# A change to a kernel

A Trainium2 kernel in raw Bass. Each change is traced through the code before it is run; then its result is given, and at the end why.

## The inputs

The reference program's inputs, by name, type and shape:

~~~text
x: float32 [2, 1024, 256]
cond_2048: float32 [2, 512]
cond_1024: float32 [2, 256]
mask_BxS_ik0: int32 [2, 1024]
mask_BxS_ff1: float32 [2, 1024]
L0_cond_ln_g: float32 [256]
L0_cond_ln_b: float32 [256]
L0_cond_ada_w: float32 [768, 512]
L0_cond_ada_b: float32 [768]
L0_cond_in_proj_w: float32 [1024, 256]
L0_cond_conv_w: float32 [512, 4]
L0_cond_conv_b: float32 [512]
L0_cond_x_proj_w: float32 [96, 512]
L0_cond_dt_proj_w: float32 [512, 64]
L0_cond_dt_proj_b: float32 [512]
L0_cond_A_log: float32 [512, 16]
L0_cond_D_param: float32 [512]
L0_cond_out_proj_w: float32 [256, 512]
L1_cond_norm1_g: float32 [256]
L1_cond_norm1_b: float32 [256]
L1_cond_norm2_g: float32 [256]
L1_cond_norm2_b: float32 [256]
L1_cond_Wx: float32 [512, 256]
L1_cond_bx: float32 [512]
L1_cond_Wz: float32 [512, 256]
L1_cond_bz: float32 [512]
L1_cond_Wf: float32 [256, 512]
L1_cond_bf: float32 [256]
L1_cond_Wada: float32 [768, 512]
L1_cond_bada: float32 [768]
L1_cond_Wc1: float32 [512, 512]
L1_cond_bc1: float32 [512]
L1_cond_Wc2: float32 [512, 512]
L1_cond_bc2: float32 [512]
L1_cond_Wdbc1: float32 [96, 512]
L1_cond_Wdt1: float32 [512, 64]
L1_cond_bdt1: float32 [512]
L1_cond_Alog1: float32 [512, 16]
L1_cond_Dp1: float32 [512]
L1_cond_Wdbc2: float32 [96, 512]
L1_cond_Wdt2: float32 [512, 64]
L1_cond_bdt2: float32 [512]
L1_cond_Alog2: float32 [512, 16]
L1_cond_Dp2: float32 [512]
L2_cond_norm_scale: float32 [256]
L2_cond_norm_bias: float32 [256]
L2_cond_Wq: float32 [256, 256]
L2_cond_bq: float32 [256]
L2_cond_Wk: float32 [256, 256]
L2_cond_bk: float32 [256]
L2_cond_Wv: float32 [256, 256]
L2_cond_bv: float32 [256]
L2_cond_film_emb_W: float32 [512, 512]
L2_cond_film_emb_b: float32 [512]
L2_cond_film_norm_scale: float32 [256]
L2_cond_film_norm_bias: float32 [256]
L2_cond_film_out_W: float32 [256, 256]
L2_cond_film_out_b: float32 [256]
L3_cond_norm_w: float32 [256]
L3_cond_norm_b: float32 [256]
L3_cond_q_w: float32 [256, 256]
L3_cond_q_b: float32 [256]
L3_cond_k_w: float32 [256, 256]
L3_cond_k_b: float32 [256]
L3_cond_v_w: float32 [256, 256]
L3_cond_v_b: float32 [256]
L3_cond_emb_w: float32 [512, 512]
L3_cond_emb_b: float32 [512]
L3_cond_sb_norm_w: float32 [256]
L3_cond_sb_norm_b: float32 [256]
L3_cond_out_w: float32 [256, 256]
L3_cond_out_b: float32 [256]
~~~

## The kernel

This version passes the check below. Parts that the changes do not touch are left out, as marked.

~~~python
import concourse.bass as bass
import concourse.mybir as mybir
from concourse.alu_op_type import AluOpType as ALU
from contextlib import ExitStack
F32 = mybir.dt.float32
BF16 = mybir.dt.bfloat16
I32 = mybir.dt.int32
ACT = mybir.ActivationFunctionType
AX = mybir.AxisListType
P = 128
BATCH = 2
SEQ = 1024
D = 256
# ... lines 14 to 17 left out
HEADS = 16
HD = D // HEADS
# ... lines 20 to 22 left out
TT = SEQ // P
TC = 512
CHUNKS = SEQ // TC
# ... lines 26 to 46 left out
WA_Q, WA_K, WA_V, WA_O, NWA = 0, KD * D, 2 * KD * D, 3 * KD * D, 4 * KD * D
TERMS = [(0, 0), (0, 1), (1, 0), (1, 1), (0, 2), (2, 0)]
K_MAX = len(TERMS) * HD + 3
K_EXP = K_MAX + 3
MASKED = -1000000.0
# ... lines 52 to 58 stand in the diff
NEVER = -1e30
STAGES = [("ada", 0, len(ADA_PIECES[0]))]
for _b in range(BATCH):
    STAGES += [("0xT", _b, 4), ("0in", _b, 16), ("0xp", _b, 2), ("0dt", _b, 8)]
    if _b == 0:
# ... lines 64 to 89 left out
def build(nc, x, cond_t, cols_in, rows_in, ada_w, ada_b, w0, w1, wdt, w23, mask2_row, mask2_col, mask3_row, mask3_col,
          out):
    ctx = ExitStack()
    with ctx:
        def sb(name, shape, dt=F32):
            return ctx.enter_context(nc.sbuf_tensor(name, shape, dt))
        def sem(name):
            return ctx.enter_context(nc.semaphore(name))
        xt = sb("xt", [P, BATCH * TT, D])
        xn_next = sb("xn_next", [P, TT, D])
        slots = sb("slots", [P, 5, KE * SEQ])
        wl1 = sb("wl1", [P, max(NW1, 4 * TT * D)])
        wdts = sb("wdts", [RANK, 3, DI])
        wl23 = sb("wl23", [P, 2, NWA])
# ... lines 104 to 109 left out
        bcs = sb("bcs", [3 * 2 * NS, SEQ], BF16)
        ident = sb("ident", [P, P])
# ... lines 112 to 128 left out
        psum = ctx.enter_context(nc.psum_tensor("psum", [P, 8, 512], F32))
        scr_ada = nc.dram_tensor("scr_ada", [BATCH, NADA], F32)
        scr_qk = nc.dram_tensor("scr_qk", [BATCH, 2, 3, D, SEQ], BF16)
        scr_mask = nc.dram_tensor("scr_mask", [BATCH, 3, SEQ], BF16)
        scr_max = nc.dram_tensor("scr_max", [JOBS, 3, UNITS, P], BF16)
        A, B, C, E, F = range(5)
# ... lines 135 to 152 left out
        xp_out = hflat[0:XP, 0:SEQ]
        xp_late = ada[:, :, :].rearrange("p b n -> p (b n)")[0:XP, 0:SEQ]
        dt_low, bc_raw, bc_rest = xp_out[0:RANK, :], xp_out[RANK:XP, :], hflat[RANK:XP, SEQ:2 * SEQ]
        bc_hi = hflat[RANK:XP, 2 * SEQ:2 * SEQ + SEQ // 2].bitcast(BF16)
        bc_mid = hflat[RANK:XP, 2 * SEQ + SEQ // 2:3 * SEQ].bitcast(BF16)
        SCANS = [("0", 0, 0, C, False), ("0", 1, 0, C, False)]
        for b in range(BATCH):
            SCANS += [("1", b, 1, C, False), ("1", b, 2, F, True)]
# ... lines 161 to 188 left out
        ld_stack = [sem(f"ld_stack{n}") for n in range(QUADS)]
        ld_max = [sem(f"ld_max{n}") for n in range(QUADS)]
        scored, maxed = sem("scored"), sem("maxed")
        max_found, max_turned, max_read = sem("max_found"), sem("max_turned"), sem("max_read")
        max_split, max_stored = sem("max_split"), sem("max_stored")
        v3_ready, quads_clear, v_quad_ready = sem("v3_ready"), sem("quads_clear"), sem("v_quad_ready")
        shifted, exped, weighed_v = sem("shifted"), sem("exped"), sem("weighed_v")
        o_out, o_turned, inverted, normalized = sem("o_out"), sem("o_turned"), sem("inverted"), sem("normalized")
        class Layer2:
            def __init__(self, areas, scalars, head_scalars):
# ... lines 199 to 205 left out
                self.never = areas[5][:, KD * P:KD * P + SEQ]
# ... lines 207 to 211 left out
        L2 = [Layer2([slots[:, n, h * half_slot:(h + 1) * half_slot] for n, h in halves], small[:, 0:3 * KD], gain[:, :]),
# ... lines 213 to 215 left out
        def part(flat, dims, **kw):
            return flat.rearrange(dims, **kw)
        x3 = [part(wl1[:, 0:2048], "p (i d) -> p i d", i=TT), xn_next[:, :, :]]
        x3T = [part(a, "p (k t) -> p k t", k=KD) for a in (wl1[:, 2048:4096], slots[:, E, 0:2048])]
        q3T = [part(a, "p (k t) -> p k t", k=KD) for a in (wl1[:, 4096:6144], slots[:, E, 2048:4096])]
        k3T = part(wl1[:, 6144:8192], "p (k t) -> p k t", k=KD)
        v3 = [part(hflat[:, b * 2048:(b + 1) * 2048], "p (i d) -> p i d", i=TT) for b in range(BATCH)]
        rest3 = wl1[:, 0:2048]
        q_parts = [slots[:, F, n * 1024:n * 1024 + 1024].bitcast(BF16) for n in range(3)]
        k_parts = [slots[:, F, 3072:4096].bitcast(BF16), wl1[:, 2048:3072].bitcast(BF16), wl1[:, 3072:4096].bitcast(BF16)]
        stacks = [slots[:, n, :].bitcast(BF16).rearrange("p (s h t) -> p s h t", s=2, h=QH) for n in range(QUADS)]
        y3 = [part(wl1[:, b * 2048:(b + 1) * 2048], "p (i d) -> p i d", i=TT) for b in range(BATCH)]
        h3T = [part(wl1[:, a:a + 2048], "p (k t) -> p k t", k=KD) for a in (4096, 6144)]
# ... lines 229 to 235 stand in the diff
        max_parts = [shift[0:UNITS, P:P + 64].bitcast(BF16), shift[0:UNITS, P + 64:2 * P].bitcast(BF16),
                     heads[0:UNITS, 0:64].bitcast(BF16)]
        inv3 = head_scale[:, :].rearrange("p (i h) -> p i h", i=TT)
        def sync_layer2(sp):
            for b in range(BATCH):
                sp.dma_start(L2[b].mask, mask2_row[b:b + 1, :].to_broadcast([P, SEQ])).then_inc(ld_mask2, 16)
        def sync_mask3(sp):
            for b in range(BATCH):
                if b:
                    sp.wait_ge(mask_split, b)
                sp.dma_start(bc_raw, mask3_row[b:b + 1, :].to_broadcast([XP - RANK, SEQ])).then_inc(ld_mask3, 16)
# ... lines 247 to 250 left out
        def sync_layer3(sp):
# ... lines 252 to 258 left out
            def load_stack(job):
                b, quad = job // QUADS, job % QUADS
                for r, pair in enumerate(TERMS):
                    for side in range(2):
                        src = scr_qk[b, side, pair[side]].rearrange("(g h d) t -> g d h t", g=QUADS, d=HD)[quad]
                        sp.dma_start(stacks[quad][r * HD:(r + 1) * HD, side], src).then_inc(ld_stack[quad], 16)
                mask_src = scr_mask[b].rearrange("r (o t) -> r o t", o=1).to_broadcast([3, QH, SEQ])
                sp.dma_start(stacks[quad][K_MAX - 3:K_MAX, 1], mask_src).then_inc(ld_stack[quad], 16)
            def load_max(job):
# ... lines 268 to 271 left out
                quad = job % QUADS
                sp.dma_start(stacks[quad][K_MAX:K_EXP, 0], scr_max[job].rearrange("r (h i) n -> r h (i n)", i=TT)).then_inc(ld_max[quad], 16)
            store_parts(0)
            sp.wait_ge(ones_set, 1)
            for job in range(QUADS - 1):
                load_stack(job)
            store_parts(1)
            sp.wait_ge(ones_set, 2)
            load_stack(QUADS - 1)
            load_max(0)
            for job in range(JOBS):
# ... lines 283 to 289 stand in the diff
            def state(n, k):
                pool.wait_ge(c_out, cc * NS + n + 1)
                for p in range(PAIRS):
                    if c < CHUNKS - 1:
# ... lines 294 to 297 left out
                    pool.tensor_tensor(h, h, cbuf[:, k:k + 1, :].to_broadcast([P, 2, TC]), ALU.mult).then_inc(weighed, 1)
            with pool.Fori(0, NS // 2) as i:
                for k in range(2):
                    state(i * 2 + k, k)
        def pool_norms(pool, b):
            pool.wait_ge(x1_normalized, b + 1)
            pool.tensor_tensor(x1, x1, per_column(gain[:, :]), ALU.mult).then_inc(pool_step, 1)
# ... lines 305 to 307 left out
            pool.tensor_tensor(xn_next[:, :, :], xn_next[:, :, :], per_column(rows[:, R_G2:R_G2 + D]), ALU.mult).then_inc(pool_step, 1)
            pool.wait_ge(pool_step, 2 * b + 2)
            pool.tensor_tensor(xn_next[:, :, :], xn_next[:, :, :], per_column(rows[:, R_B2:R_B2 + D]), ALU.add).then_inc(xn_ready, 1)
        def pool_attention(pool):
            pool.wait_ge(x_updated, 3 * BATCH)
            pool.memset(slots[96:K_EXP, A:E, :], TWO_ONES).then_inc(ones_set, 1)
            pool.wait_ge(ones_set, 1)
            pool.wait_ge(qk_split, 2 * BATCH)
            pool.memset(slots[96:K_EXP, E:E + 1, :], TWO_ONES).then_inc(ones_set, 1)
            pool.wait_ge(ones_set, 2)
            for n in range(2):
                ins = pool.memset(v_quad[n], 0.0)
            ins.then_inc(quads_clear, 1)
            pool.wait_ge(quads_clear, 1)
            for n in range(2):
                ins = pool.memset(v_quad[n][:, :, :, HD:HD + 1], 1.0)
            ins.then_inc(quads_clear, 1)
            for job in range(JOBS):
                b, quad = job // QUADS, job % QUADS
                pool.wait_ge(v3_ready, b + 1)
# ... lines 328 to 334 stand in the diff
            w2, w3 = (wl23[:, n, :].rearrange("p (w k m) -> p w k m", w=4, k=KD) for n in range(2))
            for b in range(BATCH):
                if b:
                    pe.wait_ge(xn_ready, 2 * BATCH + b + 1)
# ... lines 339 to 343 left out
            for b in range(BATCH):
                pe.wait_ge(kn_ready, b + 1)
                g = FIRST["2k", b]
                for pair in range(TT // 2):
                    ps = bank(g)
                    for q in range(2):
                        t0 = (pair * 2 + q) * P
                        for k in range(KD):
                            last = pe.transpose(ps[:, q * D + k * P:q * D + (k + 1) * P], L2[b].kT[:, k, t0:t0 + P], ident[:, :])
                    last.then_inc(prod, 1)
                    g += 1
            for b in range(BATCH):
# ... lines 356 to 358 left out
                for k in range(KD):
                    for i in range(TT):
                        last = pe.matmul(ps[:, k * P:(k + 1) * P], L2[b].v[:, i, k * P:(k + 1) * P],
                                         L2[b].k[:, i, k * P:(k + 1) * P], start=i == 0, stop=i == TT - 1)
                last.then_inc(prod, 1)
# ... lines 364 to 366 left out
            for b in range(BATCH):
# ... lines 368 to 370 left out
                for pair in range(TT // 2):
                    ps = bank(g)
                    for q in range(2):
                        t0 = (pair * 2 + q) * P
                        for k in range(KD):
                            last = pe.matmul(ps[:, q * D + k * P:q * D + (k + 1) * P], L2[b].qT[:, k, t0:t0 + P],
                                             L2[b].outer[:, k, :], start=True, stop=True)
                    last.then_inc(prod, 1)
# ... lines 379 to 385 stand in the diff
                pe.wait_ge(evac, FIRST["3qT", b])
                project(FIRST["3qT", b], w3[:, 0], x3T[b], KD, KD)
# ... lines 388 to 475 stand in the diff
                pe.wait_ge(h_ready, n * BATCH + b + 1)
                to_wide(FIRST[layer + "hT", b], h[b])
                pe.wait_ge(evac, FIRST[layer + "hT", b] + 4)
                to_tokens(FIRST[layer + "out", b], hT[b], w, KD)
        def scalar_attention(act, move, wide_out, tokens_out, project_out, deviation, load_table):
# ... lines 481 to 487 left out
            load_table(ACT.Exp)
            for b in range(BATCH):
                act.wait_ge(q_shifted, b + 1)
                act.activation(L2[b].q_flat, L2[b].q_flat, ACT.Exp).then_inc(q_exp, 1)
                act.wait_ge(k_masked, b + 1)
                for k in range(KD):
                    ins = act.activation(L2[b].kT[:, k, :], L2[b].kT[:, k, :], ACT.Exp, bias=L2[b].k_neg_max[:, k:k + 1],
                                         accum_out=L2[b].k_den[:, k:k + 1])
                ins.then_inc(k_exp, 1)
            for b in range(BATCH):
                tokens_out(FIRST["2k", b], L2[b].k)
            for b in range(BATCH):
                g = FIRST["2m", b]
                move(g, L2[b].outer, psum[:, g % 8, 0:KD * P].rearrange("p (k e) -> p k e", k=KD))
            for b in range(BATCH):
                wide_out(FIRST["2qT", b], L2[b].qT)
# ... lines 504 to 510 stand in the diff
                    for half in range(2):
                        at = half * 512
                        act.wait_ge(prod, g + 1)
                        act.activation(hi[:, mt, at:at + 512], psum[:, g % 8, :], ACT.Identity, bias=cols[:, bias + mt:bias + mt + 1])
                        move(g, dst[:, mt, at:at + 512], bias=cols[:, bias + mt:bias + mt + 1])
# ... lines 516 to 518 left out
            for b in range(BATCH):
                wide_out(FIRST["3xT", b], x3T[b])
                if b:
                    act.wait_ge(parts_stored, 96 * b)
                split_out(FIRST["3qT", b], q3T[b], q_parts[0], C_BQ3)
                tokens_out(FIRST["3v", b], v3[b])
                if b:
                    act.wait_ge(qk_split, 2 * b)
# ... lines 527 to 539 stand in the diff
            for b in range(BATCH):
                load_table(ACT.Silu)
                act.wait_ge(h_conditioned, n * BATCH + b + 1)
                act.activation(h[b], h[b], ACT.Silu).then_inc(h_ready, 1)
                wide_out(FIRST[layer + "hT", b], hT[b])
# ... lines 545 to 547 left out
        def vector_attention(dve, link, normalize, condition, affine, shift_queries):
# ... lines 549 to 560 left out
            dve.sem_inc(rows_used, 1)
# ... lines 562 to 568 left out
            for b in range(BATCH):
                dve.tensor_scalar(L2[b].never, L2[b].mask, 1.0, NEVER, ALU.is_equal, ALU.mult)
            for b in range(BATCH):
# ... lines 572 to 576 left out
                dve.tensor_tensor(m.v, m.v, per_token(keep2[:, b * TT:(b + 1) * TT]), ALU.mult).then_inc(v_ready, 1)
                dve.wait_ge(evac, FIRST["2kT", b] + 4)
                link(dve.tensor_tensor(m.kT, m.kT, m.never.rearrange("p (o t) -> p o t", o=1).to_broadcast([P, KD, SEQ]), ALU.add))
                dve.tensor_reduce(m.k_neg_max, m.kT, AX.X, ALU.max, negate=True).then_inc(k_masked, 1)
            for b in range(BATCH):
                m = L2[b]
                dve.wait_ge(k_exp, b + 1)
                link(dve.reciprocal(m.k_inv, m.k_den))
                for k in range(KD):
                    ins = dve.tensor_scalar(m.kT[:, k, :], m.kT[:, k, :], m.k_inv[:, k:k + 1], None, ALU.mult)
                ins.then_inc(kn_ready, 1)
                dve.wait_ge(q_exp, b + 1)
                link(dve.tensor_reduce(m.head_inv, by_head(m.q), AX.X, ALU.add))
                link(dve.reciprocal(m.head_inv, m.head_inv))
                dve.tensor_tensor(by_head(m.q), by_head(m.q), over_head(m.head_inv), ALU.mult).then_inc(qn_ready, 1)
            for b in range(BATCH):
                dve.wait_ge(evac, FIRST["2m", b] + 1)
                dve.tensor_tensor(L2[b].outer, L2[b].outer, heads[:, :].rearrange("p (o e) -> p o e", o=1).to_broadcast([P, KD, P]),
                                  ALU.mult).then_inc(outer_ready, 1)
# ... lines 596 to 602 stand in the diff
                if b == 0:
                    dve.wait_ge(ld_rows, 48)
                    dve.wait_ge(ld_adarows, 128)
                affine(x3[b], R_NG).then_inc(xn_ready, 1)
            for b in range(BATCH):
                for side, (src, parts) in enumerate(((q3T[b], q_parts), (k3T, k_parts))):
# ... lines 609 to 611 left out
                    flat = src.rearrange("p k t -> p (k t)")
                    link(dve.tensor_tensor(rest3, flat, parts[0], ALU.subtract))
                    link(dve.tensor_copy(parts[1], rest3))
                    dve.tensor_tensor(parts[2], rest3, parts[1], ALU.subtract).then_inc(qk_split, 1)
                    dve.wait_ge(qk_split, 2 * b + side + 1)
# ... lines 617 to 637 stand in the diff
                    dve.wait_ge(max_stored, 48 * job)
                link(dve.tensor_copy(max_parts[0], neg_max))
# ... lines 640 to 667 stand in the diff
        def over_head(v):
            return v.rearrange("p (n o) -> p n o", o=1).to_broadcast([P, TT * HEADS, HD])
        block = ctx.enter_context(nc.Block())
        @block.sync
        def _(sp):
# ... lines 673 to 676 left out
            def load_conditioning(n):
                sp.dma_start(adab[n], ada_b[:, parts[n]].to_broadcast([BATCH, parts[n].stop - parts[n].start])).then_inc(ld_ada[n], 16)
# ... lines 679 to 686 left out
            sp.dma_start(rows[:, :], rows_in[0:1, :].to_broadcast([P, NROWS])).then_inc(ld_rows, 16)
# ... lines 688 to 691 left out
            def load_rows(layer):
                sp.dma_start(rows[:, :], rows_in[layer - 1:layer, :].to_broadcast([P, NROWS])).then_inc(ld_rows, 16)
            def load_conditioning_rows(layer, dst):
                for b in range(BATCH):
                    src = scr_ada[b:b + 1, ADA0[layer]:ADA0[layer] + ADA[layer]]
                    sp.dma_start(dst[:, b, 0:ADA[layer]], src.to_broadcast([P, ADA[layer]])).then_inc(ld_adarows, 16)
# ... lines 698 to 708 left out
            sp.dma_start(wl23[:, 0, :], w23[:, 0, :]).then_inc(ld_w23, 16)
# ... lines 710 to 714 left out
            sp.dma_start(wl23[:, 1, :], w23[:, 1, :]).then_inc(ld_w23, 16)
# ... lines 716 to 724 left out
        def _(pool):
            pool.memset(ident[:, :], 0.0).then_inc(made, 1)
# ... lines 727 to 729 left out
            pool.affine_select(out=ident[:, :], in_=ident[:, :], compare_op=ALU.not_equal, fill=1.0, base=0,
                               pattern=[[-1, P]], channel_multiplier=1).then_inc(made, 1)
            for part in range(3):
                pool.affine_select(out=pick[:, :], in_=pick[:, :], compare_op=ALU.not_equal, fill=1.0,
                                   base=-2 * NS * part, pattern=[[-1, 2 * NS]], channel_multiplier=1).then_inc(made, 1)
                pool.wait_ge(made, 5 + part)
            by_head = heads[:, :].rearrange("p (j d) -> p j d", d=HD)
            pool.affine_select(out=by_head, in_=by_head, compare_op=ALU.is_ge, fill=0.0, base=0,
                               pattern=[[-HD, P // HD], [0, HD]], channel_multiplier=1).then_inc(made, 1)
            pool.wait_ge(made, 8)
            pool.affine_select(out=by_head, in_=by_head, compare_op=ALU.is_ge, fill=0.0, base=HD - 1,
                               pattern=[[HD, P // HD], [0, HD]], channel_multiplier=-1).then_inc(made, 1)
            pool.wait_ge(made, 9)
            pool.memset(eps[:, :], EPS).then_inc(consts_ready, 1)
            for s in range(len(SCANS)):
                if s in (1, 2):
                    pool_norms(pool, s - 1)
                _, _, _, slot, _ = SCANS[s]
                for e in range(KE // 2, KE):
                    pool.wait_ge(dt_ready, s * KE + e + 1)
                    pool.tensor_tensor(chan(E)[:, e, :], chan(A)[:, e, :], chan(slot)[:, e, :], ALU.mult).then_inc(w_late, 1)
# ... lines 751 to 754 left out
        def _(pe):
# ... lines 756 to 759 left out
            def to_wide(g, src):
                for k in range(KD):
                    for half in range(2):
                        ps = bank(g)
                        for q in range(4):
                            last = pe.transpose(ps[:, q * P:(q + 1) * P], src[:, half * 4 + q, k * P:(k + 1) * P], ident[:, :])
                        last.then_inc(prod, 1)
                        g += 1
            def project(g, w, src, m_tiles, k_tiles, m=P):
                for mt in range(m_tiles):
                    for half in range(2):
                        ps = bank(g)
                        for k in range(k_tiles):
                            last = pe.matmul(ps[0:m, :], w[:, k, mt * m:(mt + 1) * m], src[:, k, half * 512:half * 512 + 512],
                                             start=k == 0, stop=k == k_tiles - 1)
                        last.then_inc(prod, 1)
                        g += 1
            def to_tokens(g, src, w, k_tiles):
                for pair in range(TT // 2):
                    ps = bank(g)
                    for q in range(2):
                        t0 = (pair * 2 + q) * P
                        for k in range(k_tiles):
                            last = pe.matmul(ps[:, q * D:(q + 1) * D], src[:, k, t0:t0 + P], w[:, k, :],
                                             start=k == 0, stop=k == k_tiles - 1)
                    last.then_inc(prod, 1)
                    g += 1
            def conditioning(n):
                pe.wait_ge(ld_ada[n], 32)
                for g, (at, size) in enumerate(ADA_PIECES[n]):
                    ps = bank(FIRST["ada", n] + g)
                    for k in range(KE):
                        a0 = at - ADA0[n]
                        last = pe.matmul(ps[0:BATCH, 0:size], sct[:, k, :], adaw[n][:, k, a0:a0 + size], start=k == 0, stop=k == KE - 1)
                    last.then_inc(prod, 1)
# ... lines 795 to 817 left out
            def chunk(s, c):
                _, b, which, slot, backward = SCANS[s]
                cc = s * CHUNKS + c
                at = (CHUNKS - 1 - c if backward else c) * TC
                def spread(n, c=c):
                    cc = s * CHUNKS + c
                    at = (CHUNKS - 1 - c if backward else c) * TC
# ... lines 825 to 827 left out
                    for half in range(2):
                        row = pick[:, half * NS + n:half * NS + n + 1] if isinstance(n, int) else \
                            pick[:, bass.ds(n + half * NS, 1)]
                        last = pe.matmul(psum[:, 4 + half, :], row.to_broadcast([96, P]), bcs[:, at:at + TC],
                                         start=True, stop=True)
                    last.then_inc(bcast, 1)
# ... lines 834 to 910 left out
        def _(act):
            steps = [0]
            def link(ins):
                steps[0] += 1
                ins.then_inc(act_step, 1)
                act.wait_ge(act_step, steps[0])
            def move(g, dst, src=None, func=ACT.Identity, **kw):
                act.wait_ge(prod, g + 1)
                ps = psum[:, g % 8, :] if src is None else src
                act.activation(dst, ps, func, **kw).then_inc(evac, 1)
# ... lines 921 to 948 left out
            def scan_inputs(s, b, xp, dt, c_dtb):
# ... lines 950 to 955 left out
                for step in range(KE + 1):
                    if step < KE:
                        project_out(FIRST[dt, b] + 2 * step, chan(A)[:, step:step + 1, :], 1, bias=c_dtb + step)
                    if step:
                        e = step - 1
                        act.wait_ge(abs_ready, s * KE + e + 1)
                        act.activation(tmp[:, e, :], tmp[:, e, :], ACT.Exp).then_inc(exp_ready, 1)
# ... lines 963 to 974 left out
            def chunk(s, c):
                _, b, which, slot, backward = SCANS[s]
                cc = s * CHUNKS + c
                at = (CHUNKS - 1 - c if backward else c) * TC
# ... lines 979 to 981 left out
                def state(n, k, first):
# ... lines 983 to 987 left out
                    act.activation(cbuf[:, k, :], psum[:, 5, :], ACT.Identity).then_inc(c_out, 1)
                    for e in range(KE):
# ... lines 990 to 998 left out
                        act.activation(psum[:, 6 + e % 2, :], dt[:, e, at:at + TC], ACT.Exp, scale=a).then_inc(decay, 1)
# ... lines 1000 to 1003 left out
                def sums_out(c):
                    cc = s * CHUNKS + c
                    at = (CHUNKS - 1 - c if backward else c) * TC
                    act.wait_ge(summed, (cc + 1) * NS * KE)
                    for e in range(KE):
                        act.activation(chan(slot)[:, e, at:at + TC], psum[:, e, :], ACT.Identity).then_inc(y_out, 1)
# ... lines 1010 to 1026 left out
            act.activation(cols[:, C_A:C_A + KE * NS], cols[:, C_A:C_A + KE * NS], ACT.Exp).then_inc(cols_ready, 1)
            act.activation(cols[:, C_A1:C_A1 + 2 * KE * NS], cols[:, C_A1:C_A1 + 2 * KE * NS], ACT.Exp).then_inc(cols_ready, 1)
# ... lines 1029 to 1067 left out
        def _(dve):
            steps = [0]
            def link(ins):
                steps[0] += 1
                ins.then_inc(dve_step, 1)
                dve.wait_ge(dve_step, steps[0])
            norms = [0]
            def normalize(src, dst, signal=None):
                norms[0] += 1
                for i in range(TT):
                    last = dve.bn_stats(stats[:, i, :], src[:, i, :])
                link(last)
                for i in range(TT):
                    last = dve.bn_aggr(mv[:, i, :], stats[:, i, :])
                last.then_inc(var_ready, 1)
                dve.wait_ge(std_ready, norms[0])
                link(dve.reciprocal(rstd[:, :], std[:, :]))
                for i in range(TT):
                    last = dve.tensor_scalar(dst[:, i, :], src[:, i, :], mv[:, i, 0:1], rstd[:, i:i + 1], ALU.subtract, ALU.mult)
                if signal is None:
                    link(last)
                else:
                    last.then_inc(signal, 1)
# ... lines 1091 to 1121 left out
            def scan_inputs(s, b, xp, dt, slot):
# ... lines 1123 to 1127 left out
                for e in range(KE):
                    dve.wait_ge(evac, FIRST[dt, b] + 2 * e + 2)
                    dve.scalar_tensor_tensor(tmp[:, e, :], v[:, e, :], -1.0, v[:, e, :], ALU.mult, ALU.min).then_inc(abs_ready, 1)
# ... lines 1131 to 1133 left out
                for e in range(KE // 2):
                    dve.wait_ge(dt_ready, s * KE + e + 1)
                    dve.tensor_tensor(tmp[:, e, :], v[:, e, :], src[:, e, :], ALU.mult).then_inc(w_ready, 1)
# ... lines 1137 to 1141 left out
            def chunk(s, c):
                backward = SCANS[s][4]
                cc = s * CHUNKS + c
                at = (CHUNKS - 1 - c if backward else c) * TC
                w = chan(E)
                way = slice(None, None, -1) if backward else slice(None)
                def load(n, k, p, c=c):
                    cc = s * CHUNKS + c
                    at = (CHUNKS - 1 - c if backward else c) * TC
# ... lines 1151 to 1155 left out
                    dve.tensor_tensor(hbuf[:, k, 2 * p:2 * p + 2, :], w[:, 2 * p:2 * p + 2, at:at + TC],
                                      psum[:, 4, :].rearrange("p (o t) -> p o t", o=1).to_broadcast([P, 2, TC]),
                                      ALU.mult).then_inc(dbu, 1)
                def scan(n, k, p):
                    dve.wait_ge(dbu, n * PAIRS + (cc * NS * PAIRS + p + 1))
                    for e in (2 * p, 2 * p + 1):
# ... lines 1162 to 1167 left out
                        dve.tensor_tensor_scan(h, psum[:, 6 + e % 2, way], h, start, ALU.mult, ALU.add).then_inc(scanned, 1)
# ... lines 1169 to 1192 left out
            for which in range(3):
                for e in range(KE):
                    col = (C_D if which == 0 else C_D1 + (which - 1) * KE) + e
                    last = dve.tensor_scalar(diag_d[:, which, e, :], ident[:, :], cols[:, col:col + 1], None, ALU.mult)
            last.then_inc(a_ready, 1)
# ... lines 1198 to 1228 left out
            for b in range(BATCH):
# ... lines 1230 to 1233 left out
                for e in range(KE):
                    dve.wait_ge(evac, FIRST["0in", b] + 2 * e + 2)
                    for tap in range(CONV):
                        wcol = cols[:, C_CONVW + e * CONV + CONV - 1 - tap:C_CONVW + e * CONV + CONV - tap]
                        if tap == 0:
                            last = dve.tensor_scalar(u[:, e, :], xi[:, e, :], wcol, None, ALU.mult)
                        else:
                            last = dve.scalar_tensor_tensor(u[:, e, tap:SEQ], xi[:, e, 0:SEQ - tap], wcol, u[:, e, tap:SEQ],
# ... lines 1242 to 1244 left out
                    last.then_inc(conv_ready, 1)
# ... lines 1246 to 1248 left out
                for e in range(KE):
                    dve.wait_ge(y_out, ((b + 1) * CHUNKS - 1) * KE + e + 1)
                    dve.tensor_tensor(chan(C)[:, e, :], chan(C)[:, e, :], chan(B)[:, e, :], ALU.mult).then_inc(gated, 1)
# ... lines 1252 to 1254 left out
                ins = dve.tensor_tensor(xb, xb, ssm, ALU.add)
                ins.then_inc(x_updated, 1)
# ... lines 1257 to 1356 left out
~~~

## The check

Each version is built for the chip and then run in the instruction-level simulator with its race detector on. The run must end, and the outputs must be finite and agree with the reference within bounds. A version can fail by a data race, a semaphore race, a deadlock, NaN or inf, wrong values, a read of memory that it has not written, or a refusal by the build. The simulator fills memory that was never written with NaN and refuses most reads of bytes that still belong to an earlier tile.

## Change 1, to the kernel above

~~~diff
--- before.py
+++ after.py
@@ -52,7 +52,7 @@
 QH = 4
 QUADS = HEADS // QH
 JOBS = BATCH * QUADS
-LEAD = TT + 2
+LEAD = TT + 3
 UNITS = QH * TT
 LOADS = 2 * len(TERMS) + 1
 TWO_ONES = 1.0019378662109375
@@ -229,7 +229,9 @@
         v_quad = [part(wl1[:, a:a + 1024], "p (i h c) -> p i h c", i=TT, h=QH) for a in (4096, 5120)]
         oT = wl1[:, 6144:7168]
         o3 = [tok(F, b) for b in range(BATCH)]
-        probs = slots[:, F, :].rearrange("p (n t) -> p n t", n=4)
+        probs = [[slots[:, F, h * SEQ:(h + 1) * SEQ] for h in range(QH)],
+                 [part(xn_next[:, :, :], "p i d -> p (i d)")[:, h * SEQ:(h + 1) * SEQ] for h in range(2)] +
+                 [wl23[:, 0, h * SEQ:(h + 1) * SEQ] for h in range(2)]]
         half_max = gain[:, 0:2 * UNITS].rearrange("p (a u) -> p a u", a=2)
         row_max, neg_max = gain[:, 2 * UNITS:3 * UNITS], gain[0:UNITS, P:2 * P]
         max_rest = shift[0:UNITS, 0:P]
@@ -283,7 +285,7 @@
                 if job + 1 < JOBS:
                     load_max(job + 1)
                 if job + QUADS < JOBS:
-                    sp.wait_ge(shifted, (job + 1) * UNITS)
+                    sp.wait_ge(shifted, (job + 1) * 2 * UNITS)
                     load_stack(job + QUADS)
         def pool_chunk(pool, s, c):
             cc = s * CHUNKS + c
@@ -328,7 +330,7 @@
                 if job == 0:
                     pool.wait_ge(quads_clear, 2)
                 if job >= 2:
-                    pool.wait_ge(weighed_v, (job - 1) * UNITS + 4)
+                    pool.wait_ge(weighed_v, (job - 1) * TT)
                 pool.tensor_copy(v_quad[job % 2][:, :, :, 0:HD],
                                  v3[b].rearrange("p i (g h d) -> p i g h d", g=QUADS, d=HD)[:, :, quad]).then_inc(v_quad_ready, 1)
         def tensor_attention(pe, bank, to_wide, project, to_tokens):
@@ -379,7 +381,6 @@
                     g += 1
             film_products(pe, "2", 0, [m.y for m in L2], [m.hT for m in L2], w2[:, 3], to_wide, to_tokens)
             pe.wait_ge(ld_w23, 32)
-            pe.sem_inc(weighed_v, 4)
             for b in range(BATCH):
                 pe.wait_ge(xn_ready, 3 * BATCH + b + 1)
                 to_wide(FIRST["3xT", b], x3[b])
@@ -388,88 +389,80 @@
                 to_tokens(FIRST["3v", b], x3T[b], w3[:, 2], KD)
                 project(FIRST["3kT", b], w3[:, 1], x3T[b], KD, KD)
             pe.wait_ge(evac, FIRST["3hT", 0])
-            def max_tile(job, i, n, banks):
+            def max_tile(job, i, n):
                 st, h, half = stacks[job % QUADS], n // 2, n % 2
-                lhs = st[0:K_MAX, 0, h, bass.ds(i * P, P)] if not isinstance(i, int) else st[0:K_MAX, 0, h, i * P:(i + 1) * P]
-                pe.wait_ge(maxed, i * (2 * QH) + (job * 2 * UNITS + n + 5 - banks))
-                pe.matmul(psum[:, 8 - banks + n % banks, :], lhs, st[0:K_MAX, 1, h, half * 512:half * 512 + 512],
-                          start=True, stop=True).then_inc(scored, 1)
+                f = job * 2 * UNITS + i * 2 * QH + n
+                if f >= 4:
+                    pe.wait_ge(maxed, f - 3)
+                if job and i == 0 and n == 3:
+                    pe.wait_ge(max_read, job)
+                pe.matmul(psum[:, 4 + n % 4, :], st[0:K_MAX, 0, h, i * P:(i + 1) * P],
+                          st[0:K_MAX, 1, h, half * 512:half * 512 + 512], start=True, stop=True).then_inc(scored, 1)
             def start_max(job):
                 pe.wait_ge(ld_stack[job % QUADS], 16 * LOADS * (job // QUADS + 1))
-                if job:
-                    pe.wait_ge(max_read, job)
             def turn_max(job):
                 pe.wait_ge(max_found, job + 1)
-                pe.transpose(psum[0:UNITS, 6, 0:P], row_max, ident[:, :]).then_inc(max_turned, 1)
-            def scores(job, i, h):
-                st = stacks[job % QUADS]
-                lhs = st[0:K_EXP, 1, h, bass.ds(i * P, P)] if not isinstance(i, int) else st[0:K_EXP, 1, h, i * P:(i + 1) * P]
-                pe.wait_ge(exped, i * QH + (job * UNITS + h + 1))
-                for half in range(2):
-                    last = pe.matmul(psum[:, 2 + h % 2 * 2 + half, :], lhs, st[0:K_EXP, 0, h, half * 512:half * 512 + 512],
-                                     start=True, stop=True)
-                last.then_inc(shifted, 1)
-            def first_scores(job):
-                pe.wait_ge(ld_max[job % QUADS], 16 * (job // QUADS + 1))
-                scores(job, 0, 0)
-                scores(job, 0, 1)
-            def weigh(job, i, h, half):
-                if half == 0:
-                    if i == 0 and h == 0:
+                pe.transpose(psum[0:UNITS, 7, 0:P], row_max, ident[:, :]).then_inc(max_turned, 1)
+            def group(job, a, ip):
+                return (job * 2 + a) * (TT // 2) + ip
+            def score(job, a, ip, u):
+                st, (il, h) = stacks[job % QUADS], divmod(u, QH)
+                i, n = ip * 2 + il, group(job, a, ip) * 2 * QH + u
+                if n >= 3:
+                    pe.wait_ge(exped, n - 2)
+                pe.matmul(psum[:, 1 + n % 3, :], st[0:K_EXP, 1, h, i * P:(i + 1) * P],
+                          st[0:K_EXP, 0, h, a * 512:a * 512 + 512], start=True, stop=True).then_inc(shifted, 1)
+            def weigh(job, a, ip):
+                g = group(job, a, ip)
+                if ip == 0:
+                    if a == 0:
                         pe.wait_ge(v_quad_ready, job + 1)
-                        pe.wait_ge(normalized, job + 1)
-                    pe.wait_ge(exped, job * UNITS + i * QH + h + 3)
-                ins = pe.matmul(psum[h * 32:h * 32 + 32, half, :], v_quad[job % 2][:, i, h, :],
-                                probs[:, h, half * 512:half * 512 + 512], start=i == 0, stop=i == TT - 1)
-                if half:
-                    ins.then_inc(weighed_v, 1)
-            def max_tiles(job, tiles):
-                start_max(job)
-                with pe.Fori(0, tiles) as i:
-                    for n in range(2 * QH):
-                        max_tile(job, i, n, 4)
-            max_tiles(0, TT)
-            turn_max(0)
-            max_tiles(1, LEAD - TT)
-            pe.wait_ge(maxed, LEAD * 2 * QH + 4)
-            first_scores(0)
-            for job in range(JOBS):
-                for i in range(TT):
-                    max_job, max_i = divmod(job * TT + i + LEAD, TT)
-                    ahead, turn = max_job < JOBS, max_i == 0 and max_job <= JOBS
-                    half_tiles = iter(range(2 * QH))
-                    def find(count):
-                        if ahead:
-                            for _ in range(count):
-                                max_tile(max_job, max_i, next(half_tiles), 2)
+                    if job or a:
+                        pe.wait_ge(normalized, job * 2 + a)
+                pe.wait_ge(exped, (g + 1) * 2 * QH)
+                for il in range(2):
                     for h in range(QH):
-                        later = i + (h + 2) // QH
-                        if not (turn and h == 0):
-                            find(1)
-                        if later < TT:
-                            scores(job, later, (h + 2) % QH)
-                        if turn and h == 0:
-                            turn_max(max_job - 1)
-                            weigh(job, i, 0, 0)
-                            if ahead:
-                                start_max(max_job)
-                                find(2)
-                            continue
-                        find(1)
-                        if h == 0:
-                            weigh(job, i, 0, 0)
-                        else:
-                            if h == 1:
-                                weigh(job, i, 0, 1)
-                            weigh(job, i, h, 0)
-                            weigh(job, i, h, 1)
-                if job + 1 < JOBS:
-                    first_scores(job + 1)
-                pe.wait_ge(o_out, job + 1)
-                for i in range(TT):
-                    last = pe.transpose(psum[:, i // 4, i % 4 * P:(i % 4 + 1) * P], oT[:, i * P:(i + 1) * P], ident[:, :])
+                        last = pe.matmul(psum[h * 32:h * 32 + 32, 0, :], v_quad[job % 2][:, ip * 2 + il, h, :],
+                                         probs[g % 2][h][:, il * 512:il * 512 + 512], start=ip == 0 and il == 0,
+                                         stop=ip == TT // 2 - 1 and il == 1)
+                last.then_inc(weighed_v, 1)
+            def turn_out(n):
+                pe.wait_ge(o_out, n + 1)
+                for i in range(4):
+                    last = pe.transpose(psum[:, 0, i * P:(i + 1) * P], oT[:, i * P:(i + 1) * P], ident[:, :])
                 last.then_inc(o_turned, 1)
-            pe.wait_ge(normalized, JOBS + 1)
+            start_max(0)
+            for i in range(TT):
+                for n in range(2 * QH):
+                    max_tile(0, i, n)
+            start_max(1)
+            for i in range(LEAD - TT):
+                for n in range(2 * QH):
+                    if i == 0 and n == 2:
+                        turn_max(0)
+                    max_tile(1, i, n)
+            for g in range(JOBS * TT):
+                half, ip = divmod(g, TT // 2)
+                job, a = divmod(half, 2)
+                max_job, max_i = divmod(g + LEAD, TT)
+                if ip == 0 and a == 0:
+                    pe.wait_ge(ld_max[job % QUADS], 16 * (job // QUADS + 1))
+                if max_job < JOBS and max_i == 0:
+                    start_max(max_job)
+                for u in range(2 * QH):
+                    if max_i == 0 and u == 2 and max_job <= JOBS:
+                        turn_max(max_job - 1)
+                    score(job, a, ip, u)
+                    if max_job < JOBS:
+                        max_tile(max_job, max_i, u)
+                    if u == QH - 1 and g:
+                        half_before, ip_before = divmod(g - 1, TT // 2)
+                        weigh(half_before // 2, half_before % 2, ip_before)
+                if ip == 0 and half:
+                    turn_out(half - 1)
+            weigh(JOBS - 1, 1, TT // 2 - 1)
+            turn_out(2 * JOBS - 1)
+            pe.wait_ge(normalized, 2 * JOBS)
             film_products(pe, "3", 1, y3, h3T, w3[:, 3], to_wide, to_tokens)
         def film_products(pe, layer, n, h, hT, w, to_wide, to_tokens):
             for b in range(BATCH):
@@ -504,7 +497,6 @@
             for b in range(BATCH):
                 tokens_out(FIRST["2y", b], L2[b].y)
             film_moves(act, "2", 0, [m.y for m in L2], [m.hT for m in L2], [m.o for m in L2], wide_out, tokens_out, deviation, load_table)
-            act.sem_inc(exped, 2)
             def split_out(g, dst, hi, bias):
                 hi = part(hi, "p (k t) -> p k t", k=KD)
                 for mt in range(KD):
@@ -527,13 +519,13 @@
                 split_out(FIRST["3kT", b], k3T, k_parts[0], C_BK3)
             load_table(ACT.Exp)
             act.wait_ge(parts_stored, 96 * BATCH)
-            for job in range(JOBS):
-                with act.Fori(0, TT) as i:
-                    for h in range(QH):
-                        act.wait_ge(shifted, i * QH + (job * UNITS + h + 1))
-                        act.wait_ge(weighed_v, i * QH + (job * UNITS + h + 1))
-                        act.activation(probs[:, h, :], psum[:, 2 + h % 2 * 2:4 + h % 2 * 2, :].rearrange("p a t -> p (a t)"),
-                                       ACT.Exp).then_inc(exped, 1)
+            for g in range(JOBS * TT):
+                if g >= 2:
+                    act.wait_ge(weighed_v, g - 1)
+                for u in range(2 * QH):
+                    n, (il, h) = g * 2 * QH + u, divmod(u, QH)
+                    act.wait_ge(shifted, n + 1)
+                    act.activation(probs[g % 2][h][:, il * 512:il * 512 + 512], psum[:, 1 + n % 3, :], ACT.Exp).then_inc(exped, 1)
             film_moves(act, "3", 1, y3, h3T, o3, wide_out, tokens_out, deviation, load_table)
         def film_moves(act, layer, n, h, hT, o, wide_out, tokens_out, deviation, load_table):
             deviation()
@@ -596,7 +588,6 @@
             dve.wait_ge(evac, FIRST["2y", BATCH - 1] + 4)
             film("2", 0, [m.y for m in L2], [m.o for m in L2])
             dve.sem_inc(rows_used, 1)
-            dve.sem_inc(maxed, 4)
             dve.sem_inc(normalized, 1)
             for b in range(BATCH):
                 normalize(xt[:, b * TT:(b + 1) * TT, :], x3[b])
@@ -617,21 +608,20 @@
                 token_mask = m3c[:, b * TT:(b + 1) * TT].rearrange("p (i o) -> p i o", o=1).to_broadcast([P, TT, D])
                 link(dve.tensor_tensor(v3[b], v3[b], per_column(rows[:, R_BV:R_BV + D]), ALU.add))
                 dve.tensor_tensor(v3[b], v3[b], token_mask, ALU.mult).then_inc(v3_ready, 1)
-            def max_tiles(job, start, stop, banks):
-                with dve.Fori(start, stop) as i:
-                    for h in range(QH):
-                        for half in range(2):
-                            dve.wait_ge(scored, i * (2 * QH) + (job * 2 * UNITS + 2 * h + half + 1))
-                            dve.tensor_reduce(half_max[:, half, bass.ds(i + h * TT, 1)], psum[:, 8 - banks + (2 * h + half) % banks, :],
-                                              AX.X, ALU.max).then_inc(maxed, 1)
+            def max_half(job, i, n):
+                if job and i == 0 and n == 0:
+                    dve.wait_ge(max_found, job)
+                dve.wait_ge(scored, job * 2 * UNITS + i * 2 * QH + n + 1)
+                at = i + n // 2 * TT
+                dve.tensor_reduce(half_max[:, n % 2, at:at + 1], psum[:, 4 + n % 4, :], AX.X, ALU.max).then_inc(maxed, 1)
             def close_max(job):
-                dve.wait_ge(maxed, (job + 1) * 2 * UNITS + 4)
+                dve.wait_ge(maxed, (job + 1) * 2 * UNITS)
                 if job:
                     dve.wait_ge(max_turned, job)
                 dve.tensor_tensor(row_max, half_max[:, 0, :], half_max[:, 1, :], ALU.max).then_inc(max_found, 1)
             def split_max(job):
                 dve.wait_ge(max_turned, job + 1)
-                ins = dve.tensor_scalar(neg_max, psum[0:UNITS, 6, 0:P], -1.0, None, ALU.mult)
+                ins = dve.tensor_scalar(neg_max, psum[0:UNITS, 7, 0:P], -1.0, None, ALU.mult)
                 ins.then_inc(max_read, 1)
                 dve.wait_ge(max_read, job + 1)
                 if job:
@@ -640,28 +630,45 @@
                 link(dve.tensor_tensor(max_rest, neg_max, max_parts[0], ALU.subtract))
                 link(dve.tensor_copy(max_parts[1], max_rest))
                 dve.tensor_tensor(max_parts[2], max_rest, max_parts[1], ALU.subtract).then_inc(max_split, 1)
-            max_tiles(0, 0, TT, 4)
+            def take_out(n):
+                dve.wait_ge(weighed_v, (n + 1) * (TT // 2))
+                dve.tensor_copy(oT[:, 0:512], psum[:, 0, :]).then_inc(o_out, 1)
+            def divide_out(n):
+                b, quad, i0 = n // 2 // QUADS, n // 2 % QUADS, n % 2 * 4
+                dve.wait_ge(o_turned, n + 1)
+                sums = psum[:, 0, :].rearrange("p (i h c) -> p i h c", h=QH, c=32)
+                inv = inv3[:, 0:4, :]
+                dve.reciprocal(inv, sums[:, :, :, HD:HD + 1].rearrange("p i h o -> p i (h o)")).then_inc(inverted, 1)
+                dve.wait_ge(inverted, n + 1)
+                dst = y3[b].rearrange("p i (g h d) -> p i g h d", g=QUADS, d=HD)[:, i0:i0 + 4, quad]
+                dve.tensor_tensor(dst, sums[:, :, :, 0:HD], inv.rearrange("p i (h o) -> p i h o", o=1)
+                                  .to_broadcast([P, 4, QH, HD]), ALU.mult).then_inc(normalized, 1)
+            for i in range(TT):
+                for n in range(2 * QH):
+                    max_half(0, i, n)
             close_max(0)
-            split_max(0)
-            max_tiles(1, 0, LEAD - TT, 4)
-            for job in range(JOBS):
-                b, quad = job // QUADS, job % QUADS
-                if job + 1 < JOBS:
-                    max_tiles(job + 1, LEAD - TT, TT, 2)
-                    close_max(job + 1)
-                    split_max(job + 1)
-                if job + 2 < JOBS:
-                    max_tiles(job + 2, 0, LEAD - TT, 2)
-                dve.wait_ge(weighed_v, (job + 1) * UNITS + 4)
-                dve.tensor_copy(oT, psum[:, 0:2, :].rearrange("p a t -> p (a t)")).then_inc(o_out, 1)
-                dve.wait_ge(o_turned, job + 1)
-                sums = psum[:, 0:2, :].rearrange("p a (i h c) -> p (a i) h c", h=QH, c=32)
-                dve.reciprocal(inv3, sums[:, :, :, HD:HD + 1].rearrange("p i h o -> p i (h o)")).then_inc(inverted, 1)
-                dve.wait_ge(inverted, job + 1)
-                dst = y3[b].rearrange("p i (g h d) -> p i g h d", g=QUADS, d=HD)[:, :, quad]
-                dve.tensor_tensor(dst, sums[:, :, :, 0:HD], inv3.rearrange("p i (h o) -> p i h o", o=1)
-                                  .to_broadcast([P, TT, QH, HD]), ALU.mult).then_inc(normalized, 1)
-            dve.wait_ge(normalized, JOBS + 1)
+            for i in range(LEAD - TT):
+                for n in range(2 * QH):
+                    if i == 0 and n == 3:
+                        split_max(0)
+                    max_half(1, i, n)
+            for g in range(JOBS * TT):
+                half, ip = divmod(g, TT // 2)
+                max_job, max_i = divmod(g + LEAD, TT)
+                if max_i == 0 and max_job <= JOBS:
+                    close_max(max_job - 1)
+                for n in range(2 * QH):
+                    if max_i == 0 and n == 3 and max_job <= JOBS:
+                        split_max(max_job - 1)
+                    if ip == 0 and half and n == QH + 1:
+                        take_out(half - 1)
+                    if ip == 1 and half and n == 2:
+                        divide_out(half - 1)
+                    if max_job < JOBS:
+                        max_half(max_job, max_i, n)
+            take_out(2 * JOBS - 1)
+            divide_out(2 * JOBS - 1)
+            dve.wait_ge(normalized, 2 * JOBS)
             film("3", 1, y3, o3)
         def by_head(t):
             return t.rearrange("p i (h d) -> p (i h) d", d=HD)
~~~

### Trace

1. Hunks in order.
- `LEAD = TT + 3`, which is 11.
- `probs` becomes two buffers of four 1024-wide tiles, in slot F, `xn_next` and `wl23[:, 0]`.
- Sync waits `shifted` at 64 per job.
- Pool waits `weighed_v >= (job - 1) * TT`.
- PE drops `sem_inc(weighed_v, 4)`.
- PE attention is rewritten: scores in banks 1–3, max tiles in banks 4–7, the max transpose in bank 7, weighing and output turn in bank 0.
- ACT drops `sem_inc(exped, 2)`; its exp loop works on 512-wide tiles.
- DVE drops `sem_inc(maxed, 4)`; `sem_inc(normalized, 1)` stands as context.
- DVE `max_half`, `split_max`, `take_out` and `divide_out` replace the old loops; `normalized` now counts half jobs.

2. Constants: TT 8, QH 4, UNITS 32, JOBS 8. PE and DVE each run g = 0..63, with half = g // 4 and ip = g % 4. There are 16 halves. Each job has 64 scores, 64 max tiles and 8 weighs.

3. Sync and Pool thresholds. `score` increments `shifted` once per tile, so `(job + 1) * 2 * UNITS` is 64 for job 0 and covers that job's scores before `load_stack(4)`. Pool at job 2 waits 8, all weighs of job 0, before refilling `v_quad[0]`. Both counts fit the removed seed of 4.

4. Score ring. Score n waits `exped >= n - 2`, so exp n-3, the last reader of bank 1 + n % 3, has ended. ACT waits `shifted >= n + 1`. Score 3 waits for 1. The last score, n = 511, waits for 509. The removed `exped` seed matches these counts.

5. Probs ring. ACT at g waits `weighed_v >= g - 1`, meaning weigh g-2, the last reader of `probs[g % 2]`. PE issues weigh(g-1) at u = 3 of g and waits `exped >= 8g`. At g = 2 ACT needs one weigh, which PE issues during g = 1. No cycle appears. `weigh(63)` after the loop waits 512.

6. Do the new probs homes still hold live data? `xn_next` is `x3[1]`, whose reader is PE's `to_wide(FIRST["3xT", b], x3[b])`. PE's `pe.wait_ge(evac, FIRST["3hT", 0])` before attention follows those transposes and their evacuation. `wl23[:, 0]` is `w2`, last read by `film_products(pe, "2", ...)`. NWA is 4 * 2 * 256 = 2048, so the second buffer's slice fits. Slot F is guarded by ACT's `parts_stored` wait.

7. Max ring. Max tile f waits `maxed >= f - 3`, so reduction f-4 of the same bank has ended. The turn writes bank 7 after `max_found`, which follows all 64 reductions of that job. The next use of bank 7 is n = 3, guarded by `pe.wait_ge(max_read, job)`. At g = 5 PE turns before u = 2 and DVE splits before n = 3, so neither waits backward. `half_max` is reused only after `dve.wait_ge(max_found, job)`.

8. Main lead: g = 0 gives max job 1, tile 3, the first not done by the prologue of three. g = 52 gives 63, job 7 tile 7; g = 53 closes job 7. The last job therefore closes on both sides.

9. Bank 0 protocol. For half k, `take_out(k-1)` runs on DVE at ip 0 before n = 5, after `weighed_v >= 4k`. PE's `turn_out(k-1)` at the end of that group waits `o_out >= k` and writes bank 0 again. DVE's `divide_out(k-1)` at ip 1, before n = 2, waits `o_turned >= k` and reads bank 0 twice: the reciprocal and the final product, which increments `normalized`. PE's next write to bank 0 is the first weigh of half k, at ip 1, u = 3. Its only stated guard is `pe.wait_ge(normalized, job * 2 + a)`, which is `normalized >= k`.

10. What is `normalized` at that point? The surviving `dve.sem_inc(normalized, 1)` after film 2 makes it 1 before attention. `divide_out(0..k-1)` then brings it to k + 1. So `>= k` is already met after `divide_out(k-2)`, one division too soon. The old pair, `normalized, job + 1` and `JOBS + 1`, counted that seed; the new thresholds do not.

11. Does another wait close it? Half 1, g = 5: the wait for 1 is met by the seed alone. But max job is 2, tile 0, and `max_tile(2, 0, 3)` stands just before the weigh and waits `max_read >= 2`. DVE increments that in `split_max(1)` at n = 3, queued after `divide_out(0)` at n = 2. That largely hides the early threshold here. Max tile 0 arises when g % 8 = 5, thus for odd halves while max tiles remain.

12. Half 2, g = 9: max job 2, tile 4, so no `max_read` wait. The last max tile before the weigh is n = 3, f = 2*64 + 4*8 + 3 = 163, waiting `maxed >= 160`. That is the reductions through g = 8, all before `divide_out(1)` in DVE order. The weigh's `exped >= 72` depends on ACT and PE only, and `v_quad_ready >= 2` on Pool. `normalized >= 2` holds after the seed plus `divide_out(0)`. Nothing therefore orders PE's `start` matmuls into `psum[h*32:h*32+32, 0, :]` after DVE's reads of `sums = psum[:, 0, :]`. DVE may begin only when PE's transposes end, and PE goes straight on to g = 9, so an overlap is possible and nothing orders the two. The Trainium skill's PSUM page says a TensorE write and a VectorE access on one bank and quadrant must be kept apart by semaphores, since the chip neither arbitrates nor stalls.

13. The same shift recurs at every later even half. At the end, `dve.wait_ge(normalized, 2 * JOBS)` asks for 16 and is met by the seed and 15 divisions.

14. Operands: 512-wide fp32 outputs fit one bank, four 32-row outputs use separate quadrants, and each DVE instruction has at most one PSUM tensor input. No refusal shows. The early threshold lets waits pass and cannot block them, so it causes no deadlock.

15. Weighing: the ring counts close, and the `normalized` count does not. The first unordered access is predicted at half 2, PE's weigh into bank 0 against `divide_out(1)`. Wrong values could follow from overwritten sums, but the missing order holds whatever the timing, so a data race report is the forecast.

Verdict before the run: it fails with a data race (chance of passing: 4 in 100).

### Result

The version failed with a data race.

~~~text
PsumBankConflict: PSUM bank conflict (core 0): PE WRITE(psum) and the earlier DVE READ(psum) both use PSUM bank 0, partitions 0-31, and nothing orders them: the earlier instruction is DVE instruction #1912 and engine PE is only synchronized with DVE instructions through #1909.
Prior Instruction I-13388 : DVE Reciprocal wait:S[o_turned]>=2 out=[dt.float32@head_scale_set:[[32, 128], [1, 16]]] in=[dt.float32@psum_set+16:[[4096, 128], [32, 16]]]  update:S[inverted]++1
Current Instruction I-3934 :  PE Matmult wait:S[exped]>=72 out=[dt.float32@psum_set:[[4096, 32], [1, 512]]] in=[dt.float32@slots_set+16384:[[20480, 128], [1, 512]], dt.float32@wl1_set+5120:[[8192, 128], [1, 32]]] start_tensor_calc=True stop_tensor_calc=False tile_size=(128, 32) tile_position=(0, 0) 
~~~

## Trying a fix

Steps 10 and 12 found it. The Reciprocal on `o_turned>=2` is `divide_out(1)`; the matmul on `exped>=72` is half 2's first weigh. Removing `dve.sem_inc(normalized, 1)` makes the count equal finished divisions and also mends step 13's final waits for 16.

~~~diff
--- before.py
+++ after.py
@@ -589,5 +589,4 @@
             film("2", 0, [m.y for m in L2], [m.o for m in L2])
             dve.sem_inc(rows_used, 1)
-            dve.sem_inc(normalized, 1)
             for b in range(BATCH):
                 normalize(xt[:, b * TT:(b + 1) * TT, :], x3[b])
~~~

Without the seed, weigh k waits for k divisions, and both final waits need all 16. Half 0 needs no seed, because PE has already waited for `xn_ready`, which DVE raises later. `divide_out(k - 1)` needs only `turn_out(k - 1)`, issued before the blocked weigh, so no cycle forms. The remaining risk is a hidden fault, such as a left-out user of `xn_next` or of `normalized`. Chance of passing: 87 in 100.

The patched version passed the check.

The pass confirms that `normalized` without the seed orders every reported access in the simulator; the patched version was not run on a chip. It cures the fault at its source, adds no wait and gives up nothing of the change. The forecast's "needs only `turn_out(k - 1)`" is too narrow: in queue order `divide_out(k - 1)` also follows waits on `scored` and `weighed_v`. For odd halves up to 11, `max_read` already supplied the order.

## Why change 1 failed

A count protects a bank only if the awaited value cannot be reached before the last reader has ended, and every increment counts towards it, a seed included. The kernel before the change waited for `job + 1` beside the same seed, which protected the bank. The Trainium skill's PSUM page forbids a TensorE write beside a VectorE access in one bank and quadrant: on a chip an overlap raises a collision error and can corrupt the read (not run).

The trace in hindsight. The forecast was right, and by the real cause. Steps 9 to 12 decided it: they named `divide_out(1)`, the seed and the wait for 72. The message confirms the first and the last, and the patched version, which drops only the seed, confirms the seed.

Step 3 has a slip: "Both counts fit the removed seed of 4". Of these two, only `weighed_v` lost a seed of 4; `shifted` has none in the diff, and 64 per job is its plain count.

Step 13 names every later even half. The same early wait is also uncovered at halves 13 and 15, where no max tile is left to wait on `max_read`.

Step 13 also named an early wait at the end, 16 met by the seed and 15 divisions. The arithmetic is right, and the patched version lacks it, since 16 then needs all 16 divisions. What `film` reads first is left out, so whether this early wait does harm is not shown. Step 6's 2048 rests on `KD`, whose definition is also left out.

To carry over. When a change rebases the thresholds on a semaphore, list every increment of it, including an unchanged initial `sem_inc` in the diff's context lines. Then count at each wait: another semaphore may happen to cover some of them and hide a threshold that is too early.
